# A change to a kernel

A Trainium2 kernel in Tile for eight cores. Each change is traced through the code before it is run; then its result is given, and at the end why.

## The inputs

From the reference program:

~~~python
kernel_name = 'mk_sandwich_d2_jaxref_r8_afba7b'
~~~

The reference program's inputs, by name, type and shape, before any split over the cores:

~~~text
L0_attn_embeddings: bfloat16 [16, 256, 128]
L0_attn_guidance_trajectories: bfloat16 [64, 128]
L0_ffn_gate_w: bfloat16 [8, 128]
L0_ffn_gate_b: bfloat16 [8]
L0_ffn_w1: bfloat16 [8, 512, 128]
L0_ffn_b1: bfloat16 [8, 512]
L0_ffn_w2: bfloat16 [8, 128, 512]
L0_ffn_b2: bfloat16 [8, 128]
L1_attn_w_q: bfloat16 [1024, 128]
L1_attn_w_kv: bfloat16 [128, 128]
L1_attn_w_out: bfloat16 [128, 1024]
L1_attn_ln_g: bfloat16 [128]
L1_attn_ln_b: bfloat16 [128]
L1_attn_lno_g: bfloat16 [128]
L1_attn_lno_b: bfloat16 [128]
L1_ffn_w1_w: bfloat16 [512, 128]
L1_ffn_w1_s: bfloat16 [512]
L1_ffn_w2_w: bfloat16 [512, 128]
L1_ffn_w2_s: bfloat16 [512]
L1_ffn_h1_w: bfloat16 [512, 512]
L1_ffn_h1_s: bfloat16 [512]
L1_ffn_h2_w: bfloat16 [512, 512]
L1_ffn_h2_s: bfloat16 [512]
L1_ffn_w3_w: bfloat16 [128, 512]
L1_ffn_w3_s: bfloat16 [128]
~~~

## The kernel

This version passes the check below.

~~~python
import numpy as np
from concourse import mybir, bass
from concourse.replica_groups import CoreAddress, get_dma_mask_from_physical, logical_to_physical_core_id
F32 = mybir.dt.float32
BF = mybir.dt.bfloat16
U32 = mybir.dt.uint32
I32 = mybir.dt.int32
A = mybir.AluOpType
AF = mybir.ActivationFunctionType
AX = mybir.AxisListType.X
P = 128
EPS = 1e-5
LIMIT = 64.0 * 75.0 ** 2
def input_shard_spec():
    return {"L0_attn_embeddings": (("core_a", "core_b", "hbm"), None, None)}
def _band():
    S, W = 256, 8
    m = np.zeros((S, S), np.float32)
    for pos in range(1, S):
        w = min(pos, W)
        for k in range(W):
            idx = pos - W + k
            if idx < 0:
                continue
            j = k - (W - w)
            m[pos, idx] = np.float32(0.1) + np.float32(0.9) * np.float32(j) / np.float32(max(w - 1, 1)) if w > 1 else 0.1
    return m
def _consts():
    b = _band()
    return np.concatenate([b[0:P, 0:P].T, b[P:2 * P, 0:P].T, b[P:2 * P, P:2 * P].T], axis=1).astype(np.float32)
def _route(arm):
    base = arm.logical - arm.logical % 8
    root = logical_to_physical_core_id(base, arm.node_id_4)
    addr = CoreAddress.from_physical(root)
    masks = {r: get_dma_mask_from_physical(logical_to_physical_core_id(base + r, arm.node_id_4), root) for r in range(1, 8)}
    return addr.pnc, addr.rid, masks
def kernel(tc, ins, outs):
    nc = tc.nc
    out = outs[0]
    x_d = ins["L0_attn_embeddings"].rearrange("b s d -> (b s) d")
    w1_d = ins["L0_ffn_w1"].rearrange("e h d -> (e h) d")
    w2_d = ins["L0_ffn_w2"].rearrange("e d h -> (e d) h")
    cdram = nc.inline_tensor(_consts(), name="kconsts")
    from contextlib import ExitStack
    with ExitStack() as st:
        wp = st.enter_context(tc.sbuf_pool(name="wp", bufs=1))
        hpool = st.enter_context(tc.sbuf_pool(name="hpool", bufs=3))
        psh = [st.enter_context(tc.psum_pool(name=f"ps{h}", bufs=4)) for h in range(2)]
        def W(shape, name, dt=F32):
            return wp.tile(shape, dt, name=name)
        def PS(h, shape, name, dt=F32):
            return psh[h].tile(shape, dt, name=f"{name}_{h}", tag=f"one{h}")
        nc.scalar.preload_act_table_set("natural_log_exp_and_others")
        x = W([P, 4, P], "x", BF)
        nc.sync.dma_start(out=x[:], in_=x_d.rearrange("(n p) d -> p n d", p=P))
        guid_b = W([64, P], "guid_b", BF)
        nc.scalar.dma_start(out=guid_b[:], in_=ins["L0_attn_guidance_trajectories"][:, :])
        cst = W([P, 3 * P], "cst")
        nc.scalar.dma_start(out=cst[:], in_=cdram[:, :])
        B00, B01, B11 = cst[:, 0:P], cst[:, P:2 * P], cst[:, 2 * P:3 * P]
        gw_b = W([8, P], "gw_b", BF)
        nc.gpsimd.dma_start(out=gw_b[:], in_=ins["L0_ffn_gate_w"][:, :])
        wrm = W([P, 512], "wrm", BF)
        nc.vector.memset(wrm[:], 0.0)
        misc = W([64, P], "misc", BF)
        nc.vector.memset(misc[:], 0.0)
        epsb = W([P, 1], "epsb")
        nc.vector.memset(epsb[:], EPS)
        eps2b = W([P, 1], "eps2b")
        nc.vector.memset(eps2b[:], EPS * EPS)
        ones_f = W([P, P], "ones_f")
        nc.vector.memset(ones_f[:], 1.0)
        def warm(n, h=0):
            wps = PS(h, [P, 512], "wps")
            for _ in range(n):
                tc.keep_in_program_order(nc.tensor.matmul(wps[:], lhsT=wrm[:, 0:P], rhs=wrm[:], start=True, stop=True))
        warm(12)
        IDt = W([P, P], "IDt")
        nc.gpsimd.affine_select(out=IDt[:], in_=ones_f[:], pattern=[[1, P]], compare_op=A.is_equal, fill=0.0, base=0, channel_multiplier=-1)
        Dn = W([P, P], "Dn")
        nc.gpsimd.affine_select(out=Dn[:], in_=ones_f[:], pattern=[[1, P]], compare_op=A.is_equal, fill=0.0, base=1, channel_multiplier=-1)
        Dm = W([P, P], "Dm")
        nc.gpsimd.tensor_tensor(out=Dm[:], in0=Dn[:], in1=IDt[:], op=A.subtract)
        Eb = W([1, P], "Eb")
        nc.gpsimd.affine_select(out=Eb[:], in_=ones_f[0:1, :], pattern=[[1, P]], compare_op=A.is_equal, fill=0.0, base=-127, channel_multiplier=0)
        idb = W([P, P], "idb", BF)
        nc.gpsimd.tensor_copy(out=idb[:], in_=IDt[:])
        ID = IDt[:]
        io8 = W([P, 8], "io8")
        nc.gpsimd.iota(io8[:], [[1, 8]], base=0, channel_multiplier=0, allow_small_or_imprecise_dtypes=True)
        gb_bc = W([P, 8], "gb_bc", BF)
        nc.gpsimd.dma_start(out=gb_bc[:], in_=ins["L0_ffn_gate_b"][:].partition_broadcast(P))
        b2_b = W([8, P], "b2_b", BF)
        nc.gpsimd.dma_start(out=b2_b[:], in_=ins["L0_ffn_b2"][:, :])
        nc.gpsimd.dma_start(out=misc[0:32, :], in_=ins["L0_ffn_b1"].rearrange("e (c p) -> (e c) p", p=P))
        nc.gpsimd.dma_start(out=misc[32:33, :], in_=ins["L1_attn_ln_g"][:].rearrange("(c p) -> c p", p=P))
        nc.gpsimd.dma_start(out=misc[33:34, :], in_=ins["L1_attn_ln_b"][:].rearrange("(c p) -> c p", p=P))
        nc.gpsimd.dma_start(out=misc[34:35, :], in_=ins["L1_ffn_w3_s"][:].rearrange("(c p) -> c p", p=P))
        def bcast(n, name):
            t = W([P, n], f"bc_{name}", BF)
            nc.gpsimd.dma_start(out=t[:], in_=ins[name][:].partition_broadcast(P))
            return t
        lnog, lnob = bcast(P, "L1_attn_lno_g"), bcast(P, "L1_attn_lno_b")
        s3bc = bcast(P, "L1_ffn_w3_s")
        s1bc, s2bc = bcast(512, "L1_ffn_w1_s"), bcast(512, "L1_ffn_w2_s")
        sh1bc, sh2bc = bcast(512, "L1_ffn_h1_s"), bcast(512, "L1_ffn_h2_s")
        mhalf = W([P, 4], "mhalf")
        nc.gpsimd.memset(mhalf[:], -0.5)
        w1T = [W([P, 1, 1024], f"w1T{k}", BF) for k in range(4)]
        w2T = [W([P, 4, 256], f"w2T{k}", BF) for k in range(4)]
        for k in range(4):
            nc.sync.dma_start_transpose(out=w1T[k][:], in_=w1_d[k * 1024:(k + 1) * 1024, :])
            nc.sync.dma_start_transpose(out=w2T[k][:], in_=w2_d[k * 256:(k + 1) * 256, :])
        wkvT = W([P, 1, P], "wkvT", BF)
        nc.sync.dma_start_transpose(out=wkvT[:], in_=ins["L1_attn_w_kv"][:, :])
        wqT = W([P, 1, 1024], "wqT", BF)
        nc.sync.dma_start_transpose(out=wqT[:], in_=ins["L1_attn_w_q"][:, :])
        woT = W([P, 8, P], "woT", BF)
        nc.sync.dma_start_transpose(out=woT[:], in_=ins["L1_attn_w_out"][:, :])
        fw1R = W([P, 1, 512], "fw1R", BF)
        nc.sync.dma_start_transpose(out=fw1R[:], in_=ins["L1_ffn_w1_w"][:, :])
        fw2R = W([P, 1, 512], "fw2R", BF)
        nc.sync.dma_start_transpose(out=fw2R[:], in_=ins["L1_ffn_w2_w"][:, :])
        fh1R = W([P, 4, 512], "fh1R", BF)
        nc.sync.dma_start_transpose(out=fh1R[:], in_=ins["L1_ffn_h1_w"][:, :])
        fh2R = W([P, 4, 512], "fh2R", BF)
        nc.sync.dma_start_transpose(out=fh2R[:], in_=ins["L1_ffn_h2_w"][:, :])
        won = W([P, 1024], "won", BF)
        nc.gpsimd.dma_start(out=won[:], in_=ins["L1_attn_w_out"][:, :])
        w3n = W([P, 512], "w3n", BF)
        nc.gpsimd.dma_start(out=w3n[:], in_=ins["L1_ffn_w3_w"][:, :])
        fw3R = W([P, 4, P], "fw3R", BF)
        nc.sync.dma_start_transpose(out=fw3R[:], in_=ins["L1_ffn_w3_w"][:, :])
        guid = W([64, P], "guid")
        nc.vector.tensor_copy(out=guid[:], in_=guid_b[:])
        gsq = W([64, P], "gsq")
        gn2 = W([64, 1], "gn2")
        nc.scalar.activation(out=gsq[:], in_=guid_b[:], func=AF.Square, accum_out=gn2[:])
        gn3 = W([64, 1], "gn3")
        nc.vector.tensor_scalar(out=gn3[:], in0=gn2[:], scalar1=1e-16, scalar2=None, op0=A.max)
        gn4 = W([64, 1], "gn4")
        nc.scalar.activation(out=gn4[:], in_=gn3[:], func=AF.Ln)
        gn5 = W([64, 1], "gn5")
        nc.scalar.activation(out=gn5[:], in_=gn4[:], func=AF.Exp, scale=-0.5)
        gh = W([64, P], "gh")
        nc.vector.tensor_scalar(out=gh[:], in0=guid[:], scalar1=gn5[:, 0:1], scalar2=None, op0=A.mult)
        gt_ps = PS(0, [P, 64], "gt_ps")
        nc.tensor.transpose(out=gt_ps[:], in_=gh[:], identity=IDt[0:64, 0:64])
        ghT = W([P, 64], "ghT")
        nc.vector.tensor_copy(out=ghT[:], in_=gt_ps[:])
        gwT = W([P, 8], "gwT")
        mcol = W([P, 2], "mcol", BF)
        wkkT = W([P, P], "wkkT", BF)
        mT = W([P, 64], "mT")
        woC = W([P, 8, P], "woC", BF)
        fw1T = W([P, 512], "fw1T", BF)
        fw2T = W([P, 512], "fw2T", BF)
        fh1T = W([P, 4, 512], "fh1T", BF)
        fh2T = W([P, 4, 512], "fh2T", BF)
        fw3T = W([P, 4, P], "fw3T", BF)
        def gate_setup():
            gws = W([8, 1], "gws")
            nc.vector.reduce_sum(out=gws[:], in_=gw_b[:], axis=AX)
            gwc = W([8, P], "gwc")
            nc.vector.tensor_scalar(out=gws[:], in0=gws[:], scalar1=1.0 / P, scalar2=None, op0=A.mult)
            nc.vector.tensor_scalar(out=gwc[:], in0=gw_b[:], scalar1=gws[:, 0:1], scalar2=None, op0=A.subtract)
            gw_ps = PS(1, [P, 8], "gw_ps")
            nc.tensor.transpose(out=gw_ps[:], in_=gwc[:], identity=IDt[0:8, 0:8])
            nc.vector.tensor_copy(out=gwT[:], in_=gw_ps[:])
            mt_ps = PS(1, [P, 64], "mt_ps", BF)
            nc.tensor.transpose(out=mt_ps[:], in_=misc[:], identity=idb[0:64, 0:64])
            nc.vector.tensor_copy(out=mT[:], in_=mt_ps[:])
            nc.vector.memset(mcol[:, 0:1], 1.0 / P)
            nc.vector.tensor_scalar(out=mcol[:, 1:2], in0=mt_ps[:, 34:35], scalar1=1.0 / P, scalar2=None, op0=A.mult)
        f3 = W([P, 4, P], "f3")
        wmean = W([P, 12], "wmean")
        def mean_setup():
            mp = PS(0, [P, 12], "mp")
            for c in range(8):
                nc.tensor.matmul(mp[:, c:c + 1], lhsT=won[:, c * P:(c + 1) * P], rhs=mcol[:, 0:1], start=True, stop=True)
            for c in range(4):
                nc.tensor.matmul(mp[:, 8 + c:9 + c], lhsT=w3n[:, c * P:(c + 1) * P], rhs=mcol[:, 1:2], start=True, stop=True)
            nc.scalar.copy(out=wmean[:], in_=mp[:])
        def late_setup():
            for s in range(2):
                nc.gpsimd.tensor_copy(out=wkkT[:, 64 * s:64 * s + 64], in_=wkvT[:, 0, 0:64])
            nc.gpsimd.tensor_tensor(out=f3[:], in0=fw3R[:], in1=s3bc[:].unsqueeze(1).to_broadcast([P, 4, P]), op=A.mult)
            nc.gpsimd.tensor_tensor(out=fw1T[:], in0=fw1R[:, 0, :], in1=s1bc[:], op=A.mult)
            nc.gpsimd.tensor_tensor(out=fw2T[:], in0=fw2R[:, 0, :], in1=s2bc[:], op=A.mult)
            for wT, wR, sc in ((fh1T, fh1R, sh1bc), (fh2T, fh2R, sh2bc)):
                for c in range(4):
                    nc.gpsimd.tensor_tensor(out=wT[:, c, :], in0=wR[:, c, :], in1=sc[:], op=A.mult)
        def center_setup():
            nc.gpsimd.tensor_tensor(out=woC[:], in0=woT[:], in1=wmean[:, 0:8].unsqueeze(2).to_broadcast([P, 8, P]), op=A.subtract)
            nc.gpsimd.tensor_tensor(out=fw3T[:], in0=f3[:], in1=wmean[:, 8:12].unsqueeze(2).to_broadcast([P, 4, P]), op=A.subtract)
        nmax = W([1, 1], "nmax")
        kones = W([P, 1], "kones", BF)
        nc.vector.memset(kones[:], 1.0)
        def norm_setup():
            g2 = W([P, 2], "qg2")
            nc.gpsimd.tensor_tensor(out=g2[:], in0=mT[:, 32:34], in1=mT[:, 32:34], op=A.mult)
            g3 = W([P, 2], "qg3")
            nc.gpsimd.tensor_scalar(out=g3[:, 0:1], in0=g2[:, 0:1], scalar1=1.125, scalar2=None, op0=A.mult)
            nc.gpsimd.tensor_scalar(out=g3[:, 1:2], in0=g2[:, 1:2], scalar1=9.0, scalar2=None, op0=A.mult)
            wcol = W([P, 1], "wcol", BF)
            nc.gpsimd.tensor_tensor(out=wcol[:], in0=g3[:, 0:1], in1=g3[:, 1:2], op=A.add)
            qn = PS(0, [1, P], "qn")
            sq = [wp.tile([P, 512], BF, name=f"wsq{k}", tag=f"TP0{k}01") for k in range(2)]
            for k in range(2):
                nc.gpsimd.tensor_tensor(out=sq[k][:], in0=wqT[:, 0, k * 512:(k + 1) * 512], in1=wqT[:, 0, k * 512:(k + 1) * 512], op=A.mult)
            for k in range(2):
                for j in range(8):
                    nc.tensor.matmul(qn[:, k * 64:(k + 1) * 64], lhsT=wcol[:], rhs=sq[k][:].rearrange("p (h j e) -> p j h e", h=8, j=8)[:, j], start=(j == 0), stop=(j == 7))
            qh = W([1, 16], "qh")
            nc.vector.reduce_sum(out=qh[:], in_=qn[:].rearrange("p (h e) -> p h e", e=8), axis=AX)
            nc.vector.reduce_max(out=nmax[:], in_=qh[:], axis=AX)
        def check_norms():
            ks = W([P, 2, 256], "ksq", BF)
            kn = PS(1, [1, 2, 256], "kn")
            for h in range(2):
                kT = H[h]["kT"]
                nc.gpsimd.tensor_tensor(out=ks[:, h, :], in0=kT[:], in1=kT[:], op=A.mult)
                nc.tensor.matmul(kn[:, h, :], lhsT=kones[:], rhs=ks[:, h, :], start=True, stop=True)
            km = W([1, 1], "kmax")
            nc.vector.reduce_max(out=km[:], in_=kn[:].rearrange("p h n -> p (h n)"), axis=AX)
            safe = W([1, 1], "safe", I32)
            nc.vector.tensor_scalar(out=safe[:], in0=km[:], scalar1=nmax[:, 0:1], scalar2=LIMIT, op0=A.mult, op1=A.is_le)
            return safe
        def exact_attention():
            with tc.For_i(0, 8, 1) as c:
                for h in range(2):
                    d = H[h]
                    kT, qT, v, aT = d["kT"], d["qT"], d["v"], d["aT"]
                    for t in range(2):
                        n = (t + 1) * P
                        qc = W([P, P], f"xq{t}{h}", BF)
                        nc.vector.tensor_copy(out=qc[:].unsqueeze(1), in_=qT[:, bass.ds(c, 1), t * P:(t + 1) * P])
                        sp = PS(h, [P, 2, 256], "xsp")
                        for s in range(2):
                            nc.tensor.matmul(sp[:, s, 0:n], lhsT=qc[64 * s:64 * s + 64, :], rhs=kT[64 * s:64 * s + 64, 0:n], start=True, stop=True)
                        sm = hpool.tile([P, 2, 256], F32, name="xsm", tag="hU")
                        nc.vector.tensor_copy(out=sm[:, :, 0:n], in_=sp[:, :, 0:n])
                        nc.gpsimd.affine_select(out=sm[:, :, t * P:n], in_=sm[:, :, t * P:n], pattern=[[0, 2], [-1, P]], compare_op=A.is_ge, fill=-3.0e38, base=0, channel_multiplier=1)
                        mx = W([P, 2], f"xmx{t}{h}")
                        nc.vector.reduce_max(out=mx[:], in_=sm[:, :, 0:n], axis=AX)
                        nb = W([P, 2], f"xnb{t}{h}")
                        nc.vector.tensor_scalar(out=nb[:], in0=mx[:], scalar1=-1.0 / 64, scalar2=None, op0=A.mult)
                        sum_ = W([P, 2], f"xsum{t}{h}")
                        E = wp.tile([P, 2, 256], BF, name=f"xE{t}{h}", tag=f"TP0{t}0{h}")
                        for s in range(2):
                            nc.scalar.activation(out=E[:, s, 0:n], in_=sm[:, s, 0:n], func=AF.Exp, scale=1.0 / 64, bias=nb[:, s:s + 1], accum_out=sum_[:, s:s + 1])
                        ep = PS(h, [P, 2, 2, P], "xep", BF)
                        for s in range(2):
                            for k in range(t + 1):
                                nc.tensor.transpose(out=ep[:, s, k, :], in_=E[:, s, k * P:(k + 1) * P], identity=idb[:])
                        eT = wp.tile([P, 2, 2, P], BF, name=f"xeT{t}{h}", tag=f"TP0{t}1{h}")
                        nc.vector.tensor_copy(out=eT[:, :, 0:t + 1, :], in_=ep[:, :, 0:t + 1, :])
                        av = PS(h, [P, 2, 64], "xav")
                        for s in range(2):
                            for k in range(t + 1):
                                nc.tensor.matmul(av[:, s, :], lhsT=eT[:, s, k, :], rhs=v[:, k, 0:64], start=(k == 0), stop=(k == t))
                        rc = W([P, 2], f"xrc{t}{h}")
                        nc.vector.reciprocal(out=rc[:], in_=sum_[:])
                        a = W([P, 2, 64], f"xa{t}{h}", BF)
                        nc.vector.tensor_tensor(out=a[:], in0=av[:], in1=rc[:].unsqueeze(2).to_broadcast([P, 2, 64]), op=A.mult)
                        ap = PS(h, [P, P], "xap", BF)
                        nc.tensor.transpose(out=ap[:], in_=a[:].rearrange("p s e -> p (s e)"), identity=idb[:])
                        nc.vector.tensor_copy(out=aT[:, bass.ds(c, 1), t * P:(t + 1) * P], in_=ap[:].unsqueeze(1))
        b1T = lambda e, c: mT[:, e * 4 + c:e * 4 + c + 1]
        lng, lnb = mT[:, 32:33], mT[:, 33:34]
        H = [dict() for _ in range(2)]
        G = dict()
        def stats(srcs, name):
            n = len(srcs)
            mv = W([P, n, 2], f"{name}_mv")
            for t, s in enumerate(srcs):
                bs = W([P, 6], f"{name}_bs{t}")
                nc.vector.bn_stats(out=bs[:], in_=s)
                nc.vector.bn_aggr(out=mv[:, t, :], in_=bs[:])
            return mv
        def rsqrt(src, name, n=2, scale=1.0, bias=None):
            tmp = W([P, n], f"{name}_l")
            dst = W([P, n], f"{name}_r")
            nc.scalar.activation(out=tmp[:], in_=src, func=AF.Ln, scale=scale, bias=(epsb if bias is None else bias)[:, 0:1])
            nc.scalar.activation(out=dst[:], in_=tmp[:], func=AF.Exp, scale=-0.5)
            return dst
        def rsqrt_pool(src, name, n=2, scale=1.0):
            tmp = W([P, n], f"{name}_l")
            dst = W([P, n], f"{name}_r")
            nc.gpsimd.tensor_scalar(out=tmp[:], in0=src, scalar1=scale, scalar2=EPS, op0=A.mult, op1=A.add)
            nc.gpsimd.tensor_tensor(out=dst[:], in0=tmp[:], in1=mhalf[:, 0:n], op=A.pow)
            return dst
        def shift(mv, r, prev, name, n):
            t = W([P, n], f"{name}_t")
            nc.gpsimd.tensor_tensor(out=t[:], in0=mv, in1=r, op=A.mult)
            c = W([P, n], f"{name}_c")
            if prev is None:
                nc.gpsimd.tensor_scalar(out=c[:], in0=t[:], scalar1=-1.0, scalar2=None, op0=A.mult)
            else:
                nc.gpsimd.tensor_tensor(out=c[:], in0=prev, in1=t[:], op=A.subtract)
            return c
        R4 = range(4)
        def stageA():
            S = lambda shape, name, dt=F32: W(shape, f"A{name}", dt)
            mv = stats([x[:, t, :] for t in R4], "A1")
            r = rsqrt(mv[:, :, 1], "A1", 4)
            u = S([P, 4, P], "u")
            for t in R4:
                nc.vector.tensor_scalar(out=u[:, t, :], in0=x[:, t, :], scalar1=mv[:, t, 0:1], scalar2=r[:, t:t + 1], op0=A.subtract, op1=A.mult)
            dT = PS(1, [P, 4, P], "dT")
            df = PS(0, [P, 4, P], "df")
            for t in R4:
                last = t % 2 == 1
                nc.tensor.matmul(dT[:, t, :], lhsT=u[:, t, :], rhs=Dm[:], start=True, stop=last)
                if not last:
                    nc.tensor.matmul(dT[:, t, 127:128], lhsT=u[0:1, t + 1, :], rhs=Eb[:, 127:128], start=False, stop=True)
            for t in R4:
                last = t % 2 == 1
                nc.tensor.matmul(df[:, t, :], lhsT=Dm[:], rhs=u[:, t, :], start=True, stop=last)
                if not last:
                    nc.tensor.matmul(df[:, t, :], lhsT=Eb[:], rhs=u[0:1, t + 1, :], start=False, stop=True)
            dTs = S([P, 4, P], "dTs")
            nc.vector.tensor_copy(out=dTs[:, 0:2, :], in_=dT[:, 0:2, :])
            nc.scalar.copy(out=dTs[:, 2:4, :], in_=dT[:, 2:4, :])
            dots = PS(1, [P, 4, 64], "dots")
            for t in R4:
                nc.tensor.matmul(dots[:, t, :], lhsT=dTs[:, t, :], rhs=ghT[:], start=True, stop=True)
            warm(8, 1)
            m2 = S([P, 4], "m2")
            for t in R4:
                sq = S([P, P], f"sq{t}")
                nc.scalar.activation(out=sq[:], in_=df[:, t, :], func=AF.Square, accum_out=m2[:, t:t + 1])
            m2c = S([P, 4], "m2c")
            nc.vector.tensor_scalar(out=m2c[:], in0=m2[:], scalar1=1e-18, scalar2=None, op0=A.max)
            val = S([P, 4], "val")
            nc.vector.tensor_scalar(out=val[:], in0=m2[:], scalar1=1e-12, scalar2=None, op0=A.is_gt)
            lm = S([P, 4], "lm")
            nc.scalar.activation(out=lm[:], in_=m2c[:], func=AF.Ln)
            rn = S([P, 4], "rn")
            nc.scalar.activation(out=rn[:], in_=lm[:], func=AF.Exp, scale=-0.5)
            mx = S([P, 4], "mx")
            nc.vector.reduce_max(out=mx[:], in_=dots[:], axis=AX)
            rv = S([P, 4], "rv")
            nc.vector.tensor_tensor(out=rv[:], in0=rn[:], in1=val[:], op=A.mult)
            nb = S([P, 4], "nb")
            nc.vector.scalar_tensor_tensor(out=nb[:], in0=mx[:], scalar=-2.0, in1=rv[:], op0=A.mult, op1=A.mult)
            sc = S([P, 4], "sc")
            nc.vector.tensor_scalar(out=sc[:], in0=rv[:], scalar1=2.0, scalar2=None, op0=A.mult)
            E = S([P, 4, 64], "E")
            se = S([P, 4], "se")
            for t in R4:
                nc.scalar.activation(out=E[:, t, :], in_=dots[:, t, :], func=AF.Exp, scale=sc[:, t:t + 1], bias=nb[:, t:t + 1])
            mag = S([P, 4], "mag")
            nc.scalar.activation(out=mag[:], in_=lm[:], func=AF.Exp, scale=0.5)
            e4 = S([P, 4], "e4")
            nc.scalar.activation(out=e4[:], in_=mag[:], func=AF.Exp, scale=-4.0)
            eT = PS(1, [64, 4, P], "eT")
            for t in R4:
                nc.tensor.transpose(out=eT[:, t, :], in_=E[:, t, :], identity=ID)
            warm(2)
            den = S([P, 4], "den")
            nc.vector.tensor_scalar(out=den[:], in0=e4[:], scalar1=1.0, scalar2=None, op0=A.add)
            dri = S([P, 4], "dri")
            nc.vector.reciprocal(out=dri[:], in_=den[:])
            num = S([P, 4], "num")
            nc.vector.tensor_scalar(out=num[:], in0=e4[:], scalar1=-1.0, scalar2=1.0, op0=A.mult, op1=A.add)
            R = S([P, 4, P + 1], "R")
            mw = R[:, :, P]
            nc.vector.tensor_tensor(out=mw, in0=num[:], in1=dri[:], op=A.mult)
            c2 = S([P, 4], "c2")
            nc.vector.scalar_tensor_tensor(out=c2[:], in0=rv[:], scalar=0.6, in1=mw, op0=A.mult, op1=A.mult)
            eTs = S([64, 4, P], "eTs")
            nc.vector.tensor_copy(out=eTs[:, 0:2, :], in_=eT[:, 0:2, :])
            nc.vector.tensor_copy(out=eTs[:, 2:4, :], in_=eT[:, 2:4, :])
            dfc = S([P, 4, P], "dfc")
            for t in R4:
                nc.scalar.activation(out=dfc[:, t, :], in_=df[:, t, :], func=AF.Identity, scale=c2[:, t:t + 1])
            fp = PS(1, [P, 4, P], "fp")
            for t in R4:
                nc.tensor.matmul(fp[:, t, :], lhsT=eTs[:, t, :], rhs=guid[:], start=True, stop=True)
            warm(3)
            nc.vector.reduce_sum(out=se[:], in_=E[:], axis=AX)
            sr = S([P, 4], "sr")
            nc.vector.reciprocal(out=sr[:], in_=se[:])
            c1 = S([P, 4], "c1")
            nc.vector.scalar_tensor_tensor(out=c1[:], in0=sr[:], scalar=0.4, in1=mw, op0=A.mult, op1=A.mult)
            for t in R4:
                nc.vector.scalar_tensor_tensor(out=R[:, t, 0:P], in0=fp[:, t, :], scalar=c1[:, t:t + 1], in1=dfc[:, t, :], op0=A.mult, op1=A.add)
            tr = [PS(h, [P, 2, 130], "tr") for h in range(2)]
            for h in range(2):
                nc.tensor.matmul(tr[h][:, 0, 0:129], lhsT=B00, rhs=R[:, 2 * h, :], start=True, stop=True)
                nc.tensor.matmul(tr[h][:, 1, 0:129], lhsT=B01, rhs=R[:, 2 * h, :], start=True, stop=False)
                nc.tensor.matmul(tr[h][:, 1, 0:129], lhsT=B11, rhs=R[:, 2 * h + 1, :], start=False, stop=True)
            warm(6)
            x1 = W([P, 4, P], "x1")
            cs = []
            for h in range(2):
                iw = S([P, 2], f"iw{h}")
                nc.vector.tensor_scalar(out=iw[:], in0=tr[h][:, :, 128], scalar1=1e-8, scalar2=None, op0=A.max)
                iw2 = S([P, 2], f"iw2{h}")
                nc.vector.tensor_tensor(out=iw2[:], in0=iw[:], in1=iw[:], op=A.mult)
                mv = stats([tr[h][:, t, 0:128] for t in range(2)], f"A2{h}")
                v3 = S([P, 2], f"v3{h}")
                nc.vector.scalar_tensor_tensor(out=v3[:], in0=iw2[:], scalar=EPS, in1=mv[:, :, 1], op0=A.mult, op1=A.add)
                lv = S([P, 2], f"lv{h}")
                nc.scalar.activation(out=lv[:], in_=v3[:], func=AF.Ln)
                r = S([P, 2], f"r{h}")
                nc.scalar.activation(out=r[:], in_=lv[:], func=AF.Exp, scale=-0.5)
                for t in range(2):
                    nc.vector.scalar_tensor_tensor(out=x1[:, 2 * h + t, :], in0=tr[h][:, t, 0:128], scalar=r[:, t:t + 1], in1=x[:, 2 * h + t, :], op0=A.mult, op1=A.add)
                cs.append(shift(mv[:, :, 0], r[:], None, f"A2{h}", 2))
            G.update(x1=x1, c=cs)
        def gate():
            S = lambda shape, name, dt=F32: W(shape, f"G{name}", dt)
            x1 = G["x1"]
            tp = PS(0, [P, 4, P], "tp")
            for t in R4:
                nc.tensor.transpose(out=tp[:, t, :], in_=x1[:, t, :], identity=ID)
            warm(2)
            xT = S([P, 4, P], "xT")
            for h in range(2):
                nc.scalar.copy(out=xT[:, 2 * h:2 * h + 2, :], in_=tp[:, 2 * h:2 * h + 2, :])
            gp = PS(1, [P, 4, 8], "gp")
            for t in R4:
                nc.tensor.matmul(gp[:, t, :], lhsT=xT[:, t, :], rhs=gwT[:], start=True, stop=True)
            mv = stats([x1[:, t, :] for t in R4], "G1")
            r = rsqrt(mv[:, :, 1], "G1", 4)
            warm(3, 1)
            mean_setup()
            warm(5, 1)
            lg = S([P, 4, 8], "lg")
            m8 = S([P, 4, 8], "m8")
            ix = S([P, 4, 8], "ix", U32)
            lg0 = S([P, 4, 8], "lg0")
            nc.vector.tensor_tensor(out=lg0[:], in0=gp[:], in1=r[:].unsqueeze(2).to_broadcast([P, 4, 8]), op=A.mult)
            nc.vector.tensor_tensor(out=lg[:], in0=lg0[:], in1=gb_bc[:].unsqueeze(1).to_broadcast([P, 4, 8]), op=A.add)
            for t in R4:
                nc.vector.max(out=m8[:, t, :], in_=lg[:, t, :])
            md = S([P, 4, 8], "md")
            nc.vector.tensor_tensor(out=md[:], in0=m8[:], in1=m8[:, :, 0:1].to_broadcast([P, 4, 8]), op=A.subtract)
            for t in R4:
                nc.vector.max_index(out=ix[:, t, :], in_max=m8[:, t, :], in_values=lg[:, t, :])
            ex = S([P, 4, 8], "ex")
            nc.scalar.activation(out=ex[:], in_=md[:], func=AF.Exp)
            gt = S([P, 4], "gt")
            nc.vector.tensor_tensor(out=gt[:], in0=ix[:, :, 1], in1=ix[:, :, 0], op=A.is_gt)
            sm = S([P, 4], "sm")
            nc.vector.reduce_sum(out=sm[:], in_=ex[:], axis=AX)
            use = S([P, 4], "use")
            nc.vector.scalar_tensor_tensor(out=use[:], in0=ex[:, :, 1], scalar=0.0, in1=gt[:], op0=A.is_gt, op1=A.mult)
            rs = S([P, 4], "rs")
            nc.vector.reciprocal(out=rs[:], in_=sm[:])
            e1 = S([P, 4], "e1")
            nc.vector.scalar_tensor_tensor(out=e1[:], in0=ex[:, :, 1], scalar=-1.0, in1=use[:], op0=A.add, op1=A.mult)
            rr = S([P, 4], "rr")
            nc.vector.tensor_tensor(out=rr[:], in0=rs[:], in1=r[:], op=A.mult)
            rw = S([P, 4], "rw")
            nc.vector.scalar_tensor_tensor(out=rw[:], in0=e1[:], scalar=1.0, in1=rr[:], op0=A.add, op1=A.mult)
            xw = S([P, 4, P], "xw", BF)
            for t in R4:
                nc.vector.tensor_scalar(out=xw[:, t, :], in0=x1[:, t, :], scalar1=mv[:, t, 0:1], scalar2=rw[:, t:t + 1], op0=A.subtract, op1=A.mult)
            xp = PS(0, [P, 4, P], "xp", BF)
            for t in R4:
                nc.tensor.transpose(out=xp[:, t, :], in_=xw[:, t, :], identity=idb[:])
            warm(3)
            xwT = S([P, 4, P], "xwT", BF)
            nc.scalar.copy(out=xwT[:, 0:2, :], in_=xp[:, 0:2, :])
            nc.vector.tensor_copy(out=xwT[:, 2:4, :], in_=xp[:, 2:4, :])
            t1 = S([P, 4], "t1")
            nc.vector.tensor_tensor(out=t1[:], in0=ix[:, :, 1], in1=use[:], op=A.mult)
            sel = S([P, 4], "sel")
            nc.vector.tensor_tensor(out=sel[:], in0=t1[:], in1=ix[:, :, 0], op=A.max)
            oh = S([P, 4, 8], "oh")
            nc.vector.tensor_tensor(out=oh[:], in0=io8[:].unsqueeze(1).to_broadcast([P, 4, 8]), in1=sel[:].unsqueeze(2).to_broadcast([P, 4, 8]), op=A.is_equal)
            ohb = S([P, 4, 8], "ohb", BF)
            nc.vector.tensor_copy(out=ohb[:], in_=oh[:])
            G.update(oh=oh, ohb=ohb, xwT=xwT)
        def moe():
            S = lambda shape, name, dt=F32: W(shape, f"M{name}", dt)
            oh, xwT, ohb = G["oh"], G["xwT"], G["ohb"]
            acc = S([P, 4, P], "acc")
            def up(e):
                ht = hpool.tile([P, 4, 512], BF, name="hT")
                for c in R4:
                    hps = PS(c % 2, [P, 512], "hps")
                    o = (e % 2) * 512 + c * P
                    nc.tensor.matmul(hps[:], lhsT=w1T[e // 2][:, 0, o:o + P], rhs=xwT[:], start=True, stop=True)
                    if c < 3 or e % 2 == 1:
                        nc.scalar.activation(out=ht[:, c, :], in_=hps[:], func=AF.Relu, bias=b1T(e, c))
                    else:
                        nc.vector.tensor_scalar(out=ht[:, c, :], in0=hps[:], scalar1=b1T(e, c), scalar2=0.0, op0=A.add, op1=A.max)
                return ht
            def down(e, ht):
                for h in range(2):
                    yps = PS(h, [P, 2, P], "yps")
                    for k in range(2):
                        t = 2 * h + k
                        for c in R4:
                            nc.tensor.matmul(yps[:, k, :], lhsT=ht[:, c, t * P:(t + 1) * P], rhs=w2T[e // 2][:, c, (e % 2) * P:(e % 2 + 1) * P], start=(c == 0), stop=(c == 3))
                    for k in range(2):
                        t = 2 * h + k
                        nc.vector.scalar_tensor_tensor(out=acc[:, t, :], in0=yps[:, k, :], scalar=oh[:, t, e:e + 1], in1=acc[:, t, :], op0=A.mult, op1=A.add)
            ht = up(0)
            op = PS(0, [8, 4, P], "op", BF)
            for t in R4:
                nc.tensor.transpose(out=op[:, t, :], in_=ohb[:, t, :], identity=idb[:])
            oT = S([8, 4, P], "oT", BF)
            nc.vector.tensor_copy(out=oT[:], in_=op[:])
            bp = PS(1, [P, 4, P], "bp")
            for t in R4:
                nc.tensor.matmul(bp[:, t, :], lhsT=oT[:, t, :], rhs=b2_b[:], start=True, stop=True)
            nc.vector.tensor_copy(out=acc[:], in_=bp[:])
            def up2(e, h):
                ht = hpool.tile([P, 4, 256], BF, name="hU")
                for b in range(2):
                    hps = PS(h, [P, 2, 256], "hpt")
                    for k in range(2):
                        o = (e % 2) * 512 + (2 * b + k) * P
                        nc.tensor.matmul(hps[:, k, :], lhsT=w1T[e // 2][:, 0, o:o + P], rhs=xwT[:, 2 * h:2 * h + 2, :], start=True, stop=True)
                    for k in range(2):
                        c = 2 * b + k
                        if c != 3 or h == 1:
                            nc.scalar.activation(out=ht[:, c, :], in_=hps[:, k, :], func=AF.Relu, bias=b1T(e, c))
                        else:
                            nc.vector.tensor_scalar(out=ht[:, c, :], in0=hps[:, k, :], scalar1=b1T(e, c), scalar2=0.0, op0=A.add, op1=A.max)
                return ht
            def down2(e, h, ht):
                yps = PS(h, [P, 2, P], "yps")
                for k in range(2):
                    for c in R4:
                        nc.tensor.matmul(yps[:, k, :], lhsT=ht[:, c, k * P:(k + 1) * P], rhs=w2T[e // 2][:, c, (e % 2) * P:(e % 2 + 1) * P], start=(c == 0), stop=(c == 3))
                for k in range(2):
                    t = 2 * h + k
                    nc.vector.scalar_tensor_tensor(out=acc[:, t, :], in0=yps[:, k, :], scalar=oh[:, t, e:e + 1], in1=acc[:, t, :], op0=A.mult, op1=A.add)
            NJ = 5
            for e in range(1, NJ):
                nt = up(e)
                if e == 2:
                    center_setup()
                    norm_setup()
                down(e - 1, ht)
                ht = nt
            prev = lambda: down(NJ - 1, ht)
            x2 = W([P, 4, P], "x2")
            def finish(h):
                mv = stats([acc[:, 2 * h + t, :] for t in range(2)], f"M2{h}")
                r = rsqrt(mv[:, :, 1], f"M2{h}")
                for t in range(2):
                    nc.vector.scalar_tensor_tensor(out=x2[:, 2 * h + t, :], in0=acc[:, 2 * h + t, :], scalar=r[:, t:t + 1], in1=G["x1"][:, 2 * h + t, :], op0=A.mult, op1=A.add)
                c = shift(mv[:, :, 0], r[:], G["c"][h][:], f"M2{h}", 2)
                H[h].update(x=x2[:, 2 * h:2 * h + 2, :], c=c)
            for h in range(2):
                for e in range(NJ, 8):
                    u = up2(e, h)
                    prev()
                    prev = lambda e=e, h=h, u=u: down2(e, h, u)
                    if h == 1 and e == NJ:
                        finish(0)
                        attn_qk(0)
            prev()
            finish(1)
        def attn_qk(h):
            d = H[h]
            S = lambda shape, name, dt=F32: W(shape, f"T{name}{h}", dt)
            x2 = d["x"]
            mv = stats([x2[:, t, :] for t in range(2)], f"T1{h}")
            rr = rsqrt(mv[:, :, 1], f"T1{h}", scale=1.0 + EPS, bias=eps2b)
            xn = S([P, 2, P], "xn", BF)
            for t in range(2):
                nc.vector.tensor_scalar(out=xn[:, t, :], in0=x2[:, t, :], scalar1=mv[:, t, 0:1], scalar2=rr[:, t:t + 1], op0=A.subtract, op1=A.mult)
            if h == 0:
                warm(4, 0)
            xp = PS(h, [P, 2 * P], "xp3", BF)
            for t in range(2):
                nc.tensor.transpose(out=xp[:, t * P:(t + 1) * P], in_=xn[:, t, :], identity=idb[:])
            xT = S([P, 2 * P], "xT", BF)
            nc.vector.tensor_scalar(out=xT[:], in0=xp[:], scalar1=lng, scalar2=lnb, op0=A.mult, op1=A.add)
            if h == 0:
                warm(3, 0)
            kp = PS(h, [P, 2 * P], "kp")
            nc.tensor.matmul(kp[:], lhsT=wkkT[:], rhs=xT[:], start=True, stop=True)
            kT = S([P, 2 * P], "kT", BF)
            (nc.vector.tensor_copy if h else nc.scalar.copy)(out=kT[:], in_=kp[:])
            qT = S([P, 8, 256], "qT", BF)
            for g in range(4):
                qp = PS(h, [P, 2, 256], "qp")
                for k in range(2):
                    c = 2 * g + k
                    nc.tensor.matmul(qp[:, k, :], lhsT=wqT[:, 0, c * P:(c + 1) * P], rhs=xT[:], start=True, stop=True)
                if g % 2 == 0 or h == 1:
                    nc.vector.tensor_copy(out=qT[:, 2 * g:2 * g + 2, :], in_=qp[:])
                else:
                    nc.scalar.copy(out=qT[:, 2 * g:2 * g + 2, :], in_=qp[:])
            vp = PS(h, [P, 2, 64], "vp")
            for t in range(2):
                nc.tensor.matmul(vp[:, t, :], lhsT=xT[:, t * P:(t + 1) * P], rhs=wkvT[:, 0, 64:128], start=True, stop=True)
            v = S([P, 2, 65], "v", BF)
            nc.gpsimd.memset(v[:, :, 64:65], 1.0)
            nc.vector.tensor_copy(out=v[:, :, 0:64], in_=vp[:])
            d.update(kT=kT, qT=qT, v=v)
        def scores(h):
            d = H[h]
            S = lambda shape, name, dt=F32: W(shape, f"T{name}{h}", dt)
            kT, qT, v = d["kT"], d["qT"], d["v"]
            P0 = [[wp.tile([P, 2, 256], BF, name=f"TP0{g}{s}{h}", tag=f"TP0{g}{s}{h}") for s in range(2)] for g in range(4)]
            P1 = [[S([P, 4, P], f"P1{g}{s}", BF) for s in range(2)] for g in range(2)]
            for g in range(4):
                sps = [PS(h, [P, 2, 256], f"sp{s}") for s in range(2)]
                for k in range(2):
                    for s in range(2):
                        nc.tensor.matmul(sps[s][:, k, :], lhsT=kT[64 * s:64 * s + 64, 0:P], rhs=qT[64 * s:64 * s + 64, 2 * g + k, :], start=True, stop=True)
                for s in range(2):
                    nc.scalar.activation(out=P0[g][s][:], in_=sps[s][:], func=AF.Exp, scale=1.0 / 64)
                    nc.gpsimd.affine_select(out=P0[g][s][:, :, 0:P], in_=P0[g][s][:, :, 0:P], pattern=[[0, 2], [1, P]], compare_op=A.is_ge, fill=0.0, base=0, channel_multiplier=-1)
                if g % 2 == 1:
                    gg = g // 2
                    sps = [PS(h, [P, 4, P], f"sq{s}") for s in range(2)]
                    for k in range(4):
                        for s in range(2):
                            nc.tensor.matmul(sps[s][:, k, :], lhsT=kT[64 * s:64 * s + 64, P:2 * P], rhs=qT[64 * s:64 * s + 64, 4 * gg + k, P:2 * P], start=True, stop=True)
                    for s in range(2):
                        nc.scalar.activation(out=P1[gg][s][:], in_=sps[s][:], func=AF.Exp, scale=1.0 / 64)
                        nc.gpsimd.affine_select(out=P1[gg][s][:], in_=P1[gg][s][:], pattern=[[0, 4], [1, P]], compare_op=A.is_ge, fill=0.0, base=0, channel_multiplier=-1)
            d.update(P0=P0, P1=P1)
        def av_out(h):
            d = H[h]
            S = lambda shape, name, dt=F32: W(shape, f"T{name}{h}", dt)
            v, P0, P1 = d["v"], d["P0"], d["P1"]
            aT = S([P, 8, 256], "aT", BF)
            for t in range(2):
                a = S([P, 16, 64], f"a{t}", BF)
                rc = S([P, 16], f"rc{t}")
                for lo, n in ((0, 6), (6, 6), (12, 4)):
                    av = PS(h, [P, n, 65], "av")
                    for i in range(n):
                        c, s = (lo + i) // 2, (lo + i) % 2
                        nc.tensor.matmul(av[:, i, :], lhsT=P0[c // 2][s][:, c % 2, t * P:(t + 1) * P], rhs=v[:, 0, :], start=True, stop=(t == 0))
                        if t == 1:
                            nc.tensor.matmul(av[:, i, :], lhsT=P1[c // 4][s][:, c % 4, :], rhs=v[:, 1, :], start=False, stop=True)
                    nc.vector.reciprocal(out=rc[:, lo:lo + n], in_=av[:, :, 64])
                    nc.vector.tensor_tensor(out=a[:, lo:lo + n, :], in0=av[:, :, 0:64], in1=rc[:, lo:lo + n].unsqueeze(2).to_broadcast([P, n, 64]), op=A.mult)
                aps = PS(h, [P, 8, P], "aps", BF)
                for c in range(8):
                    nc.tensor.transpose(out=aps[:, c, :], in_=a[:, 2 * c:2 * c + 2, :], identity=idb[:])
                nc.vector.tensor_copy(out=aT[:, :, t * P:(t + 1) * P], in_=aps[:])
            d["aT"] = aT
        def attn_tail(h):
            d = H[h]
            S = lambda shape, name, dt=F32: W(shape, f"T{name}{h}", dt)
            x2, aT = d["x"], d["aT"]
            opj = PS(h, [P, 2, P], "opj")
            for t in range(2):
                for c in range(8):
                    nc.tensor.matmul(opj[:, t, :], lhsT=aT[:, c, t * P:(t + 1) * P], rhs=woC[:, c, :], start=(c == 0), stop=(c == 7))
            ss = S([P, 2], "ss")
            for t in range(2):
                junk = S([P, P], f"jk{t}", BF)
                nc.scalar.activation(out=junk[:], in_=opj[:, t, :], func=AF.Square, accum_out=ss[:, t:t + 1])
            rs = rsqrt
            r = rs(ss[:], f"T2{h}", scale=1.0 / P)
            z2 = S([P, 2, P], "z2")
            z3 = S([P, 2, P], "z3")
            for t in range(2):
                nc.vector.scalar_tensor_tensor(out=z2[:, t, :], in0=opj[:, t, :], scalar=r[:, t:t + 1], in1=lnog[:], op0=A.mult, op1=A.mult)
            nc.vector.tensor_tensor(out=z3[:], in0=z2[:], in1=lnob[:].unsqueeze(1).to_broadcast([P, 2, P]), op=A.add)
            mv = stats([z3[:, t, :] for t in range(2)], f"T3{h}")
            r = rs(mv[:, :, 1], f"T3{h}")
            x3 = S([P, 2, P], "x3")
            for t in range(2):
                nc.vector.scalar_tensor_tensor(out=x3[:, t, :], in0=z3[:, t, :], scalar=r[:, t:t + 1], in1=x2[:, t, :], op0=A.mult, op1=A.add)
            mv2 = stats([x3[:, t, :] for t in range(2)], f"F1{h}")
            r2 = rs(mv2[:, :, 1], f"F1{h}")
            if h == 1:
                pin = S([P, 2], "pin")
                nc.scalar.activation(out=pin[:], in_=r2[:], func=AF.Gelu)
            if h == 1:
                warm(8)
            xn = S([P, 2, P], "xn4", BF)
            for t in range(2):
                nc.vector.tensor_scalar(out=xn[:, t, :], in0=x3[:, t, :], scalar1=mv2[:, t, 0:1], scalar2=r2[:, t:t + 1], op0=A.subtract, op1=A.mult)
            c = shift(mv[:, :, 0], r[:], d["c"][:], f"T3{h}", 2)
            x3s = S([P, 2, P], "x3s")
            nc.gpsimd.tensor_tensor(out=x3s[:], in0=x3[:], in1=c[:].unsqueeze(2).to_broadcast([P, 2, P]), op=A.add)
            d.update(x=x3s, xn4=xn)
        def ffn_a(h):
            d = H[h]
            S = lambda shape, name, dt=F32: W(shape, f"F{name}{h}", dt)
            xn = d["xn4"]
            xp = PS(h, [P, 2 * P], "xp4", BF)
            for t in range(2):
                nc.tensor.transpose(out=xp[:, t * P:(t + 1) * P], in_=xn[:, t, :], identity=idb[:])
            xT = S([P, 2 * P], "xT", BF)
            nc.vector.tensor_copy(out=xT[:], in_=xp[:])
            h0 = S([P, 4, 256], "h0", BF)
            for b in range(2):
                pa = PS(h, [P, 2, 256], "ffa")
                pb = PS(h, [P, 2, 256], "ffb")
                th = wp.tile([P, 2, 256], BF, name=f"Fth{b}{h}", tag=f"TP00{b}{h}")
                ga = wp.tile([P, 2, 256], BF, name=f"Fga{b}{h}", tag=f"TP01{b}{h}")
                gb = wp.tile([P, 2, 256], BF, name=f"Fgb{b}{h}", tag=f"TP02{b}{h}")
                for k in range(2):
                    c = 2 * b + k
                    nc.tensor.matmul(pa[:, k, :], lhsT=fw1T[:, c * P:(c + 1) * P], rhs=xT[:], start=True, stop=True)
                for k in range(2):
                    c = 2 * b + k
                    nc.tensor.matmul(pb[:, k, :], lhsT=fw2T[:, c * P:(c + 1) * P], rhs=xT[:], start=True, stop=True)
                if b == 1:
                    if h == 0:
                        warm(6, 1)
                tanh = nc.scalar.activation(out=th[:], in_=pa[:], func=AF.Tanh, scale=0.5)
                if h == 0:
                    tc.keep_in_program_order(tanh)
                half = nc.scalar.activation(out=gb[:], in_=pb[:], func=AF.Copy, scale=0.5)
                if h == 0:
                    tc.keep_in_program_order(half)
                nc.vector.scalar_tensor_tensor(out=ga[:], in0=th[:], scalar=1.0, in1=pa[:], op0=A.add, op1=A.mult)
                nc.vector.tensor_tensor(out=h0[:, 2 * b:2 * b + 2, :], in0=ga[:], in1=gb[:], op=A.mult)
            d["h0"] = h0
        def ffn_h(h, src, wT, nm):
            d = H[h]
            S = lambda shape, name, dt=F32: W(shape, f"F{name}{h}", dt)
            cur = d[src]
            nx = S([P, 4, 256], nm, BF)
            for b in range(2):
                hps = PS(h, [P, 2, 256], "ff" + nm)
                for k in range(2):
                    o = 2 * b + k
                    for c in range(4):
                        nc.tensor.matmul(hps[:, k, :], lhsT=wT[:, c, o * P:(o + 1) * P], rhs=cur[:, c, :], start=(c == 0), stop=(c == 3))
                nc.scalar.activation(out=nx[:, 2 * b:2 * b + 2, :], in_=hps[:], func=AF.Gelu)
            d[nm] = nx
        def ffn_c(h):
            d = H[h]
            S = lambda shape, name, dt=F32: W(shape, f"F{name}{h}", dt)
            cur = d["h2"]
            yp = PS(h, [P, 2, P], "ffy")
            for t in range(2):
                for c in range(4):
                    nc.tensor.matmul(yp[:, t, :], lhsT=cur[:, c, t * P:(t + 1) * P], rhs=fw3T[:, c, :], start=(c == 0), stop=(c == 3))
            ss = S([P, 2], "ss")
            for t in range(2):
                junk = S([P, P], f"jk{t}", BF)
                nc.scalar.activation(out=junk[:], in_=yp[:, t, :], func=AF.Square, accum_out=ss[:, t:t + 1])
            r = rsqrt_pool(ss[:], f"F2{h}", scale=1.0 / P)
            xo = W([P, 2, P], f"xo{h}", BF)
            for t in range(2):
                nc.vector.scalar_tensor_tensor(out=xo[:, t, :], in0=yp[:, t, :], scalar=r[:, t:t + 1], in1=d["x"][:, t, :], op0=A.mult, op1=A.add)
            d["xo"] = xo
        ev = [W([P, 8, 2 * P], f"ev{h}", BF) for h in range(2)]
        for h in range(2):
            nc.gpsimd.memset(ev[h][:], 0.0)
        def send(h, cc):
            recv = cc.sems[h]
            xo = H[h]["xo"]
            xof = xo[:].rearrange("p t d -> p (t d)")
            for arm in tc.SwitchCoreId([mybir.EngineType.Pool], n=128):
                pid, rid, masks = _route(arm)
                r = arm.logical % 8
                if r:
                    cc.remote_dma(ev[h][:, r, :], xof, remote_sem=recv, pid=pid, routing_id=rid, dma_engine_mask=masks[r])
                else:
                    if h == 0:
                        cc.wait_entry_barrier(synchronizes=[])
                    cc.wait_inc(recv, sum(m.bit_count() for m in masks.values()), acquire=[ev[h][:]])
        def store(h):
            xo = H[h]["xo"]
            o4 = out.rearrange("(r h) (t p) d -> h p r t d", h=2, p=P)
            nc.scalar.dma_start(out=o4[h, :, 0, :, :], in_=xo[:])
            for t in range(2):
                nc.sync.dma_start(out=o4[h, :, 1:8, t, :], in_=ev[h][:, 1:8, t * P:(t + 1) * P])
        stageA()
        gate_setup()
        gate()
        late_setup()
        moe()
        attn_qk(1)
        scores(0)
        safe = check_norms()
        av_out(0)
        scores(1)
        av_out(1)
        ok = nc.values_load(safe[:], min_val=0, max_val=1)
        with tc.If(ok == 0):
            exact_attention()
        attn_tail(0)
        attn_tail(1)
        with tc.collective(replica_groups=[list(range(8))], shared_outs=[ev[0][:], ev[1][:]], sems=2) as cc:
            ffn_a(0)
            ffn_h(0, "h0", fh1T, "h1")
            ffn_a(1)
            ffn_h(0, "h1", fh2T, "h2")
            ffn_c(0)
            ffn_h(1, "h0", fh1T, "h1")
            send(0, cc)
            ffn_h(1, "h1", fh2T, "h2")
            ffn_c(1)
            send(1, cc)
        store(0)
        store(1)
~~~

## The check

Each version is built for the chip and then run in the instruction-level simulator with its race detector on. The run must end, and the outputs must be finite and agree with the reference within bounds. A version can fail by a data race, a semaphore race, a deadlock, NaN or inf, wrong values, a read of memory that it has not written, or a refusal by the build. The simulator fills memory that was never written with NaN and refuses most reads of bytes that still belong to an earlier tile. Tile gives a tile its slot at its first write; tiles of one tag take their slots in the order in which the code first writes them, while other ready work may be reordered; a deadlock over slots is found when the kernel is built.

## Change 1, to the kernel above

~~~diff
--- before.py
+++ after.py
@@ -10,7 +10,7 @@
 AX = mybir.AxisListType.X
 P = 128
 EPS = 1e-5
-LIMIT = 64.0 * 75.0 ** 2
+LIMIT = 1.0
 def input_shard_spec():
     return {"L0_attn_embeddings": (("core_a", "core_b", "hbm"), None, None)}
 def _band():
~~~

### Trace

1. The single hunk sets `LIMIT` from `64.0 * 75.0 ** 2` (360000) to `1.0`. It feeds `scalar2=LIMIT` in `check_norms`, so it touches the I32 tile `safe`, the register `ok` and the choice at `with tc.If(ok == 0)`. No buffer, tag, shape or semaphore is edited.

2. Is the immediate legal? `tensor_scalar(... scalar1=nmax[:, 0:1], scalar2=LIMIT, op0=A.mult, op1=A.is_le)` keeps its form with another fp32 constant. The instruction stream is otherwise the same, and the passing version already built `exact_attention`, slots included. No new build fault or slot cycle follows.

3. Which way does the branch go? `safe` is 1 only if max|k|² times the q bound is at most 1. `wkkT` holds the 64 k columns twice, so `kn` sums 128 partitions, that is 2|k|². `qn` sums `wcol` times wq² over 128 partitions and 8 values of j, and `qh` then sums 8 values of e: a 64x128 weight sum scaled by 1.125·g² + 9·b². Weight draws are not printed. With standard deviation 0.02 and g near 1, 2|k|² is about 6.6 and the q sum about 3.7, a product near 24. With 1/sqrt(128) the product is in the thousands. `safe` is then 0 and the body runs, which a limit of 360000 could leave unrun.

4. Are the fallback's values right? For t=0, n=128; for t=1, n=256. `sp` is [query, s, key]. The select keeps query - key >= 0 on columns `t * P:n`. Exp uses scale 1/64 and bias -max/64, matching `scores` up to normalisation. `ep` transposes only `range(t + 1)` blocks, and `eT` copies `0:t + 1`, so no unwritten block is read. `av[:, s, :]` finishes its group for s=0 before s=1 starts, so the second start flag clears bits of a finished sum only. `ap` places (s e) on partitions, and the write to `aT[:, bass.ds(c, 1), ...]` for c=0, 3, 7 fills the same layout as `aps[:, c, :]`. The arithmetic closes as correct.

5. Are the reused slots sound? `sm` is 2x256x4 = 2048 bytes under `hU`, equal to 4x256x2. `E` and `eT` are 1024 bytes under `TP0{t}0{h}` and `TP0{t}1{h}`, equal to `P0` tiles, whose readers in `av_out` are traced before the If. Tile orders these reuses; closed.

6. Do the matmuls into `sp` share a bank? `sp = PS(h, [P, 2, 256], "xsp")` is 2x256x4 = 2048 bytes, exactly one bank. The loop issues `matmul(sp[:, s, 0:n], lhsT=qc[64 * s:64 * s + 64, :], rhs=kT[64 * s:64 * s + 64, 0:n])`. For s=0 the operands start at partition 0, for s=1 at partition 64: two different 64-row tiles of the array. Both outputs cover all 128 partitions of the same bank, columns 0..n-1 and 256..256+n-1. Between them stands no wait: both are on TensorE.

7. Does queue order save step 6? The Trainium skill's PSUM page says different row tiles cannot access one bank at the same time, that software must synchronise them, and that two such writes into one bank × quadrant raise the collision error even though the hardware has no arbitration. Its TensorE page has matmuls of distinct row groups running concurrently with starts about 4 ns apart. Disjoint columns do not help, since the conflict is on bank × quadrant. Tile gives two TensorE instructions queue order only. With N = 128 or 256 the streams overlap.

8. Does executed code elsewhere make the same access? `scores` takes `sps = [PS(h, [P, 2, 256], f"sp{s}") for s in range(2)]`, a separate bank per row tile. In `stageA` the one-row matmuls on `u[0:1, ...]` use rows that the full 128-row matmul also uses, so they are not two disjoint tiles of one mode. The fault is therefore peculiar to the fallback.

9. Remaining places: the `av` matmuls contract all 128 partitions, so they have a single row tile. `attn_tail` reads `aT` after the If, and the collective is unaltered. No hang shows.

10. The finding is the pair of row tiles writing one bank of `xsp`, met at the first trip c=0, h=0, t=0, once the limit sends execution there. Values would otherwise agree. The doubt is whether the simulator overlaps or flags same-engine row tiles; a miss there would mean a pass. The forecast is a PSUM bank conflict.

Verdict before the run: it fails with a data race (chance of passing: 39 in 100).

### Result

The version failed with a data race.

~~~text
concourse.bass_interp.WorkerRaceCondition: Worker process crashed during simulation: 1 (exit code 1), 2 (exit code 1), 3 (exit code 1), 4 (exit code 1), 5 (exit code 1), 6 (exit code 1), 7 (exit code 1), 8 (exit code 1)
Worker 1 raised bass_rust.PsumBankConflict: PSUM bank conflict (core 0): PE WRITE(xsp_0_1451) and the earlier PE WRITE(xsp_0_1451) both use PSUM bank 0, partitions 0-31, and nothing orders them: the earlier instruction is PE instruction #1010 and engine PE is only synchronized with PE instructions through #1008. PSUM collision: two Tensor Engine matmuls from different row tiles (stationary operands at SBUF partitions 0 and 64, tiling mode 64x128) write the same PSUM bank quadrant (partitions 0-127 and 0-127) without ordering. The PE array runs different row tiles of one tiling mode concurrentl [cut]
Prior Instruction I-1452 :  PE Matmult out=[dt.float32@xsp_0_1451_set:[[512, 128], [1, 128]]] in=[dt.bfloat16@TkT0_927_set:[[256, 64], [1, 128]], dt.bfloat16@xq00_1449_set:[[128, 64], [1, 128]]] start_tensor_calc=True stop_tensor_calc=True tile_size=(64, 128) tile_position=(0, 0) ldweights=False  layer=timed_kernel
Current Instruction I-1453 :  PE Matmult out=[dt.float32@xsp_0_1451_set+256:[[512, 128], [1, 128]]] in=[dt.bfloat16@TkT0_927_set+16384:[[256, 64], [1, 128]], dt.bfloat16@xq00_1449_set+8192:[[128, 64], [1, 128]]] start_tensor_calc=True stop_tensor_calc=True tile_size=(64, 128) tile_position=(64, 0) ldweights=False  update:S[PE_88]+=2 layer=timed_kernel
Prior Instruction Traceback:
File "kernel.py", line 784, in kernel
exact_attention()
File "kernel.py", line 240, in exact_attention
nc.tensor.matmul(sp[:, s, 0:n], lhsT=qc[64 * s:64 * s + 64, :], rhs=kT[64 * s:64 * s + 64, 0:n], start=True, stop=True)
~~~

## Trying a fix

Steps 6 and 7 found this. I-1452 and I-1453 are the s=0 and s=1 matmuls, tile positions (0, 0) and (64, 0), into xsp_0_1451 at offsets 0 and 256: bank 0 twice. Each row tile needs its own bank, as `scores` already gives it.

~~~diff
--- before.py
+++ after.py
@@ -236,9 +236,10 @@
                         qc = W([P, P], f"xq{t}{h}", BF)
                         nc.vector.tensor_copy(out=qc[:].unsqueeze(1), in_=qT[:, bass.ds(c, 1), t * P:(t + 1) * P])
-                        sp = PS(h, [P, 2, 256], "xsp")
+                    sps = [PS(h, [P, 256], f"xsp{s}") for s in range(2)]
+                    for s in range(2):
+                        nc.tensor.matmul(sps[s][:, 0:n], lhsT=qc[64 * s:64 * s + 64, :], rhs=kT[64 * s:64 * s + 64, 0:n], start=True, stop=True)
+                        sm = hpool.tile([P, 2, 256], F32, name="xsm", tag="hU")
                         for s in range(2):
-                            nc.tensor.matmul(sp[:, s, 0:n], lhsT=qc[64 * s:64 * s + 64, :], rhs=kT[64 * s:64 * s + 64, 0:n], start=True, stop=True)
-                        sm = hpool.tile([P, 2, 256], F32, name="xsm", tag="hU")
-                        nc.vector.tensor_copy(out=sm[:, :, 0:n], in_=sp[:, :, 0:n])
+                            nc.vector.tensor_copy(out=sm[:, s, 0:n], in_=sps[s][:, 0:n])
                         nc.gpsimd.affine_select(out=sm[:, :, t * P:n], in_=sm[:, :, t * P:n], pattern=[[0, 2], [-1, P]], compare_op=A.is_ge, fill=-3.0e38, base=0, channel_multiplier=1)
                         mx = W([P, 2], f"xmx{t}{h}")
~~~

Two live PSUM tiles never share a bank, so the row tiles separate; a reused bank is written only after its reader. Five tiles per pass rotate through four slots of `one{h}`, at most two needed together, so no slot cycle is expected. The two copies fill the same columns of `sm`. The main risk is a second fault later in the body, which had not been run: bounds, the in-place select, or the dynamic write into `aT`. Chance of passing: 83 in 100.

The patched version read memory that it had not written, or went out of bounds.

~~~text
concourse.bass_interp.WorkerFailure: Worker process crashed during simulation: 1 (exit code 1), 2 (exit code 1), 3 (exit code 1), 4 (exit code 1), 5 (exit code 1), 6 (exit code 1), 7 (exit code 1), 8 (exit code 1)
Worker 1 raised RuntimeError: Attempt to read data for psum tensor xsp1_0_1454 (id: 133) accessed memory that's potentially conflicting with
- av_0_1215 (line 52, id: 109)
(The other workers' errors are in this exception's `raised`, and on stderr.)
~~~

### A second try, on top of the first

The collision of the row tiles is gone and a second fault shows. `xsp1_0_1454` takes a slot that held `av_0_1215`, and a read of it meets bytes of that tile. At t=0, n is 128: the s=1 matmul writes 512 bytes per partition of a 1024-byte tile, while an `av` of n=6 wrote 1560. The copy names only the written columns, so either the check likely spans more of the partly written tile, or the s=1 row tile is the trouble; the message prints no reading instruction. A repair should write every byte of each tile and keep one row tile. `kT` holds k twice, so q with one half zeroed gives the same scores over 128 rows. `ep`, `sm`, `E` and `eT` are partly written too, hence exact widths.

~~~diff
--- before.py
+++ after.py
@@ -234,12 +234,13 @@
                     for t in range(2):
                         n = (t + 1) * P
-                        qc = W([P, P], f"xq{t}{h}", BF)
-                        nc.vector.tensor_copy(out=qc[:].unsqueeze(1), in_=qT[:, bass.ds(c, 1), t * P:(t + 1) * P])
-                    sps = [PS(h, [P, 256], f"xsp{s}") for s in range(2)]
-                    for s in range(2):
-                        nc.tensor.matmul(sps[s][:, 0:n], lhsT=qc[64 * s:64 * s + 64, :], rhs=kT[64 * s:64 * s + 64, 0:n], start=True, stop=True)
-                        sm = hpool.tile([P, 2, 256], F32, name="xsm", tag="hU")
+                        qc = W([P, 2, P], f"xq{t}{h}", BF)
                         for s in range(2):
-                            nc.vector.tensor_copy(out=sm[:, s, 0:n], in_=sps[s][:, 0:n])
+                            nc.vector.tensor_copy(out=qc[:, s:s + 1, :], in_=qT[:, bass.ds(c, 1), t * P:(t + 1) * P])
+                            nc.vector.memset(qc[64 - 64 * s:128 - 64 * s, s, :], 0.0)
+                        sp = PS(h, [P, 2, n], "xsp")
+                        for s in range(2):
+                            nc.tensor.matmul(sp[:, s, :], lhsT=qc[:, s, :], rhs=kT[:, 0:n], start=True, stop=True)
+                        sm = hpool.tile([P, 2, n], F32, name="xsm", tag="hU")
+                        nc.vector.tensor_copy(out=sm[:], in_=sp[:])
                         nc.gpsimd.affine_select(out=sm[:, :, t * P:n], in_=sm[:, :, t * P:n], pattern=[[0, 2], [-1, P]], compare_op=A.is_ge, fill=-3.0e38, base=0, channel_multiplier=1)
                         mx = W([P, 2], f"xmx{t}{h}")
@@ -248,12 +249,12 @@
                         nc.vector.tensor_scalar(out=nb[:], in0=mx[:], scalar1=-1.0 / 64, scalar2=None, op0=A.mult)
                         sum_ = W([P, 2], f"xsum{t}{h}")
-                        E = wp.tile([P, 2, 256], BF, name=f"xE{t}{h}", tag=f"TP0{t}0{h}")
+                        E = wp.tile([P, 2, n], BF, name=f"xE{t}{h}", tag=f"TP0{t}0{h}")
                         for s in range(2):
                             nc.scalar.activation(out=E[:, s, 0:n], in_=sm[:, s, 0:n], func=AF.Exp, scale=1.0 / 64, bias=nb[:, s:s + 1], accum_out=sum_[:, s:s + 1])
-                        ep = PS(h, [P, 2, 2, P], "xep", BF)
+                        ep = PS(h, [P, 2, t + 1, P], "xep", BF)
                         for s in range(2):
                             for k in range(t + 1):
                                 nc.tensor.transpose(out=ep[:, s, k, :], in_=E[:, s, k * P:(k + 1) * P], identity=idb[:])
-                        eT = wp.tile([P, 2, 2, P], BF, name=f"xeT{t}{h}", tag=f"TP0{t}1{h}")
+                        eT = wp.tile([P, 2, t + 1, P], BF, name=f"xeT{t}{h}", tag=f"TP0{t}1{h}")
                         nc.vector.tensor_copy(out=eT[:, :, 0:t + 1, :], in_=ep[:, :, 0:t + 1, :])
                         av = PS(h, [P, 2, 64], "xav")
~~~

Each PSUM tile of the body is now written and read over its full extent, and both score matmuls contract 128 rows, so one row tile writes the bank in queue order. The zeroed halves add exact zeros. `qc` grows by 256 bytes per partition for each of four tiles, a small SBUF cost. The doubt is that the reading instruction is not printed: slot ownership across the If and loop may be the true cause, and later lines of the body remain untested. Chance of passing: 55 in 100.

The patched version passed the check.

The pass confirms the first fault is cured: both score matmuls contract 128 rows, so one row tile fills the `xsp` bank, though no chip ran it. The overlap of two row tiles is given up. The second try misread the second message. The first try indents `sps = [...]` and its `for s in range(2):` at the level of `for t in range(2):`, so the `t` loop holds only `n` and `qc`, and the rest of the body runs inside the outer `s` loop with t = 1 and n = 256. On its first pass only `sps[0]` has been written, yet the inner loop copies `sps[1]` too. The copy did not name only written columns, n was not 128 there, and `ep`, `sm`, `E` and `eT` were not partly written in that version. Nor did that run show the collision gone, since the refused copy stands before the s=1 matmul. The first try's count of five tiles per pass and its claim that the two copies fill the same columns of `sm` also assumed the intended nesting. The second try puts the lines back into the `t` loop, with both score matmuls before the copy, and that removes the refused read. Its exact widths were not shown to be needed: `tr` passes with its last column unwritten. No other printed place needs the row-tile cure.

## Why change 1 failed

The race is what the trace and the first try said. The Trainium skill's PSUM page decides it: different row tiles may not write one bank at the same time, software must order them, and queue order on TensorE does not. Before the change, the bound of 360000 kept the branch from running.

The repair puts both score matmuls on one row tile, for which queue order is enough. That is a cure. A chip would be harmed by the failing lines too: the page measured the collision error for such writes at 4 or more columns, and here there are 128.

The second fault falls under another rule: the simulator refuses a read of bytes that still belong to an earlier tile. The first try's misplaced indentation made it: the copy of `sps[1]` came before the s=1 matmul had written it, in a slot that `av_0_1215` had held. It was a fault of the try, not of the kernel or of change 1.

The trace in hindsight. The forecast was right. Steps 6 and 7 decided it. Step 3's weight scales were a guess, since the draws are not printed; the traceback through `exact_attention()` settles that the branch ran. Step 10's doubt whether the simulator flags same-engine row tiles is settled: it does. Step 8's claim that `scores` keeps a bank per row tile holds by `sps`. Step 4's claim about the fallback's values was not reached in the failing version. The patched version leaves `check_norms` and the inputs alone, so its branch runs too, and its pass fits that claim within the bounds. The refused read of the first try came from that try's own lines, so it is no miss of the trace.

To carry over. When a changed constant makes a seldom-run branch execute, check that branch's matmuls: two of one tiling mode with operands starting at partitions 0 and 64 and outputs in one bank × quadrant need separate PSUM banks, a wait or an explicit drain between them, or one common row tile. When a patch to nested loops brings a new fault, read its indentation and the order of write and read before blaming the original code.
